# Seven-layer graph neural network with attention and sum aggregation over edges

A Trainium2 kernel in raw Bass, and a series of changes to it. Each change is traced through the code, then its result is given.

The kernel runs seven layers, each an edge phase over 52 groups of eight 128-edge tiles followed by a node phase over five chunks of 640 nodes. In the edge phase the Pool queue gathers source rows, and in attention layers also destination rows or scores, by indirect DMA into alternating buffers. The Tensor engine sums tiles through one-hot matrices in PSUM, and the Vector engine adds the sums into `acc` and `den` at register-held node offsets, scaling one column first in attention layers. The node phase normalises, applies bias, activation or layer norm, and writes the next layer's table, or after the last layer the output, to DRAM. Order between engines, and between a write and a later read on one engine, comes from explicit semaphores, most of whose wait values are computed from layer, group and chunk.

## The inputs

The reference program's inputs, by name, type and shape:

~~~text
x: float32 [3125, 256]
src: int32 [53125]
dst: int32 [53125]
edge_attr_3: float32 [53125, 3]
L0_gnn_W: float32 [256, 256]
L0_gnn_a_src: float32 [8, 32]
L0_gnn_a_dst: float32 [8, 32]
L0_gnn_edge_W: float32 [256, 3]
L0_gnn_edge_b: float32 [256]
L0_gnn_bias: float32 [256]
L1_gnn_W1l: float32 [256, 256]
L1_gnn_b1l: float32 [256]
L1_gnn_W1r: float32 [256, 256]
L1_gnn_W2l: float32 [256, 256]
L1_gnn_b2l: float32 [256]
L1_gnn_W2r: float32 [256, 256]
L1_gnn_W3l: float32 [256, 256]
L1_gnn_b3l: float32 [256]
L1_gnn_W3r: float32 [256, 256]
L2_gnn_W: float32 [256, 256]
L2_gnn_b: float32 [256]
L3_gnn_W0: float32 [256, 256]
L3_gnn_al0: float32 [4, 64]
L3_gnn_ar0: float32 [4, 64]
L3_gnn_b0: float32 [256]
L3_gnn_W1: float32 [256, 256]
L3_gnn_al1: float32 [4, 64]
L3_gnn_ar1: float32 [4, 64]
L3_gnn_b1: float32 [256]
~~~

## The kernel

This version passes the check below. Parts that the changes do not touch are left out, as marked.

~~~python
import concourse.bass as bass
from concourse import mybir
from contextlib import ExitStack
F32 = mybir.dt.float32
I32 = mybir.dt.int32
ALU = mybir.AluOpType
ACT = mybir.ActivationFunctionType
AX = mybir.AxisListType
N, E, D = 3125, 53125, 256
P = 128
FC = D // P
TILES = -(-E // P)
TILES += -TILES % 32
PAD_E = TILES * P
NPAD = -(-N // (5 * P)) * 5 * P
CH = 5 * P
NCH = NPAD // CH
SPLITS = [(0, 512), (512, CH - 512)]
WIDE = NPAD + P
BIG = 1.0e30
EPS = 1e-5
TW = D + 16
T = 8
NG = TILES // T
SLOTS = T + 1
LAYERS = [("gat_edge", 8, D + 16), ("sum", 0, D), ("sum", 0, D), ("sum", 0, D), ("sum", 0, D),
          ("gat", 4, D + 8), ("gat", 4, D + 8)]
NL = len(LAYERS)
ATT = [l for l in range(NL) if LAYERS[l][0] != "sum"]
LN_STAGES = [0, 3, 4, 6]
ROOT_STAGES = [0, 1, 2, 3]
DEN_STAGES = [0, 3, 5, 6]
FROM_ACT_STAGES = [3, 4, 5, 6]
LOADS = 23
LOADED = 16 * LOADS
CONSTS = 3 + 3 * 5
HALF_TILES = 16 * TILES // 2
DST_BEFORE = {0: 0, 5: 2 * NG, 6: 3 * NG}
TABLE_SEM = [16 * NCH * (s + max(0, s - 5)) for s in range(NL + 1)]
SEG_BEFORE = {0: 0, 5: 24 * NG, 6: 40 * NG}
def is_last(g):
    return isinstance(g, int) and g == NG - 1
def gnn_program(nc, a, out, stop):
    last_stage = NL - 1 if stop is None else stop
    ctx = ExitStack()
    with ctx:
        def sb(name, shape, dt=F32):
            return ctx.enter_context(nc.sbuf_tensor(name, shape, dt))
        def sem(name):
            return ctx.enter_context(nc.semaphore(name))
        xT = sb("xT", [P, FC, NPAD])
        rT = sb("rT", [P, FC, NPAD])
        acc = sb("acc", [P, FC, WIDE])
        den = sb("den", [9, WIDE])
        norm = sb("norm", [P, NPAD])
        w_table = [sb(f"w_table{s}", [P, FC, TW if s in (0, 5, 6) else D]) for s in range(NL)]
        w_root = {s: sb(f"w_root{s}", [P, FC, D]) for s in (1, 2, 3)}
        bias = sb("bias", [P, 7, FC])
        w_edge = sb("w_edge", [4, D])
        ident = sb("ident", [P, P])
        iota = sb("iota", [P, T * P])
        mean_w = sb("mean_w", [P, P])
        eps = sb("eps", [P, 1])
        one = sb("one", [1, 1])
        head_of = {8: sb("head_of8", [8, FC, P]), 4: sb("head_of4", [4, FC, P])}
        head_col = {8: sb("head_col8", [P, FC, 8]), 4: sb("head_col4", [P, FC, 4])}
        deg_row = sb("deg_row", [9, P])
        src_idx = sb("src_idx", [P, TILES], I32)
        dst_idx = sb("dst_idx", [P, TILES], I32)
        base = sb("base", [P, NG], I32)
# ... lines 71 to 109 left out
        ps = ctx.enter_context(nc.psum_tensor("ps", [P, 8, 512], F32))
# ... lines 111 to 120 left out
        ex_ps = [ps[:, 6 + p, 0:64] for p in range(2)]
        def wide(b):
            return ps[:, b:b + 2, :].rearrange("p b n -> p (b n)")
        tables = [nc.dram_tensor(f"table{l}", (NPAD, LAYERS[l][2]), F32, kind="Internal").ap() for l in range(NL)]
        scores = {l: nc.dram_tensor(f"scores{l}", (NPAD, 4), F32, kind="Internal").ap() for l in (5, 6)}
# ... lines 126 to 133 left out
        seg_free = sem("seg_free")
        enc_ready = sem("enc_ready")
        enc_free = sem("enc_free")
        tile_ready = sem("tile_ready")
        sum_ready = sem("sum_ready")
        added = sem("added")
        windows_done = sem("windows_done")
        more_ready = sem("more_ready")
        more_summed = sem("more_summed")
        more_added = sem("more_added")
        rescaled = sem("rescaled")
        al_ready = sem("al_ready")
        alT_ready = sem("alT_ready")
# ... lines 147 to 151 left out
        back_ready = sem("back_ready")
        ex_ready = sem("ex_ready")
        resc_ready = sem("resc_ready")
        resc_copied = sem("resc_copied")
        dve_step = sem("dve_step")
        act_step = sem("act_step")
        den_bc = sem("den_bc")
        v_ready = sem("v_ready")
        mean_ready = sem("mean_ready")
        c_ready = sem("c_ready")
        sq_ready = sem("sq_ready")
        var_ready = sem("var_ready")
        std_ready = sem("std_ready")
        to_act = sem("to_act")
        from_act = sem("from_act")
        st_ready = sem("st_ready")
        root_ready = sem("root_ready")
        root_out = sem("root_out")
        row_ready = sem("row_ready")
        row_out = sem("row_out")
        table_written = sem("table_written")
        tb_free = sem("tb_free")
        passed = sem("passed")
        built_pe = sem("built_pe")
        pool_step = sem("pool_step")
        out_written = sem("out_written")
        class Steps:
            def __init__(self, eng, s):
                self.eng, self.s, self.base, self.k, self.i, self.per = eng, s, 0, 0, 0, 0
            def enter(self, i, per):
                self.i, self.per, self.k = i, per, 0
            def leave(self, turns):
                assert self.k == self.per, (self.k, self.per)
                self.base += turns * self.per
                self.i, self.per, self.k = 0, 0, 0
            def done(self, ins):
                self.k += 1
                ins.then_inc(self.s, 1)
                return self.base + self.i * self.per + self.k
            def wait(self, at):
                self.eng.wait_ge(self.s, at)
            def then(self, ins):
                self.wait(self.done(ins))
            def flat(self):
                self.base += self.k
                self.k = 0
        n_edge_layers = last_stage + 1
        def wait_alone(eng, s, value):
            eng.wait_ge(s, value)
            eng.sem_inc(passed, 1)
# ... lines 202 to 216 left out
            def __init__(self, eng, name):
                self.eng, self.reg = eng, eng.alloc_register(name)
                eng.reg_mov(self.reg, 0)
            def now(self):
                return self.eng.snap(self.reg, min_val=0, max_val=NL * (NG + N // P + 1))
            def next(self):
                self.eng.reg_add(self.reg, self.reg, 1)
        def further_windows(eng, g, body):
            n = eng.value_load(windows[0:1, bass.ds(g, 1)], min_val=1, max_val=T)
            with eng.If(n > 1):
                with eng.Fori(1, n) as w:
                    body(w)
            eng.end_ifs()
        def store_tables(sp, s):
            last = s == last_stage
            with sp.Fori(0, NCH) as i:
# ... lines 233 to 238 left out
                else:
# ... lines 240 to 242 left out
                    if s + 1 in scores:
                        sp.dma_start(scores[s + 1][bass.ds(i * CH, CH), :].rearrange("(k p) w -> p k w", p=P),
                                     tb[:, :, D + 4:D + 8]).then_inc(table_written, 16)
                    sp.wait_ge(table_written, TABLE_SEM[s + 1] + (TABLE_SEM[s + 2] - TABLE_SEM[s + 1]) // NCH * (i + 1))
                    sp.sem_inc(tb_free, 1)
        def src_rows(l, par):
            W = LAYERS[l][2]
            return rows[:, par * T * TW:par * T * TW + T * W].rearrange("p (t w) -> p t w", t=T)
        def edge_pe(pe, l, turns):
            kind, H, W = LAYERS[l]
            mm = nc.tensor.matmul
            TH = T * H
            pe.wait_ge(row_out, 5 * NCH * (l + 1))
            def tile_sums(par, k):
                lhs = src_rows(l, par)[:, k, 0:D] if kind == "sum" else msg[:, k, :]
                for f in range(FC):
                    ins = mm(sum_ps[f], lhs[:, f * P:(f + 1) * P], onehot[:, k, :], start=k == 0, stop=k == T - 1)
                if kind != "sum":
                    ex = (ex8 if H == 8 else ex4)[:, par, k, :]
                    ins = mm(den_ps[0:ex.shape[-1], :], ex, onehot[:, k, :], start=k == 0, stop=k == T - 1)
                return ins
            def sums(g, par, k):
                pe.wait_ge(tile_ready, TILES * l + g * T + k + 1)
                ins = tile_sums(par, k)
                if k == T - 1:
                    ins.then_inc(sum_ready, 1)
                    def window(w):
                        pe.wait_ge(more_ready, turns.now() + 1)
                        for kk in range(T):
                            more = tile_sums(par, kk)
                        more.then_inc(more_summed, 1)
                        turns.next()
                    further_windows(pe, g, window)
            if kind == "sum":
                def step(g, h, par, _first):
                    pe.wait_ge(src_landed[par], HALF_TILES * l + (h + 1) * 16 * T)
                    for k in range(T):
                        sums(g, par, k)
# ... lines 281 to 283 left out
            def encode(g, h, par, half):
                pe.wait_ge(seg_landed[par], 48 * (h + 1))
                for q in range(2):
                    pe.wait_ge(enc_free, g * T // 2 + 2 * half + q + 1)
                    for j in range(2):
                        k = 4 * half + 2 * q + j
                        ins = mm(enc_ps[q][:, j, :], attr[:, par, k * P:(k + 1) * P], w_edge[:, :], start=True, stop=True)
                    ins.then_inc(enc_ready, 1)
            def step(g, h, par, first):
                n = ag + g + 1
                if kind == "gat_edge":
# ... lines 295 to 313 left out
                nc.tensor.transpose(back_ps[:, 0:TH], shifted[0:TH, :], ident[0:TH, 0:TH]).then_inc(back_ready, 1)
                wait_alone(pe, ex_ready, n)
                for f in range(FC):
                    mm(resc_ps[:, f:f + 1], head_of[H][:, f, :], rescale_e[0:H, :], start=True, stop=True)
                mm(resch_ps[0:H, :], ident[0:H, 0:H], rescale_e[0:H, :], start=True, stop=True).then_inc(resc_ready, 1)
                for k in range(T):
                    sums(g, par, k)
            group_loop(pe, step)
        def node_pe(pe, s):
# ... lines 323 to 325 left out
            if s >= 0:
                pe.wait_ge(added, NG * (s + 1) + 1)
                pe.wait_ge(windows_done, NG * (s + 1))
            with pe.Fori(0, NCH) as i:
                if s >= 0:
                    pe.wait_ge(row_out, 5 * cb + 5 * i)
                if s in ATT:
                    H = LAYERS[s][1]
                    for lo, n in SPLITS:
                        for f in range(FC):
                            ins = mm(wide(2 * f)[:, lo:lo + n], head_of[H][:, f, :], den[0:H, bass.ds(i * CH + lo, n)],
                                     start=True, stop=True)
                if s in (0, 3):
                    for lo, n in SPLITS:
                        ins = mm(wide(4)[:, lo:lo + n], deg_row[:, :], den[0:9, bass.ds(i * CH + lo, n)],
                                 start=True, stop=True)
                if s in DEN_STAGES:
                    ins.then_inc(den_bc, 1)
                if s in LN_STAGES:
                    lb = NCH * LN_STAGES.index(s)
                    for src, ready, done, b in ((v, v_ready, mean_ready, 0), (t, sq_ready, var_ready, 2)):
                        pe.wait_ge(ready, lb + i + 1)
                        for lo, n in SPLITS:
                            for f in range(FC):
                                ins = mm(wide(b)[:, lo:lo + n], mean_w[:, :], src[:, f, lo:lo + n],
                                         start=f == 0, stop=f == 1)
                        ins.then_inc(done, 1)
                pe.wait_ge(st_ready, cb + i + 1)
                x = st2 if s == 3 else st
# ... lines 355 to 370 left out
                    else:
                        w = LAYERS[s + 1][2]
                        for f in range(FC):
                            ins = mm(ps[:, b, 0:w], x[:, f, k * P:(k + 1) * P], w_table[s + 1][:, f, 0:w],
                                     start=f == 0, stop=f == 1)
                    ins.then_inc(row_ready, 1)
        def edge_act(act, l):
            H = LAYERS[l][1]
            TH = T * H
            def step(g, h, par, first):
                n = NG * ATT.index(l) + g + 1
                act.wait_ge(shift_ready, n)
                nc.scalar.activation(rescale_e[0:H, :], rescale[0:H, :], ACT.Exp)
                act.wait_ge(back_ready, n)
                nc.scalar.activation((ex8 if H == 8 else ex4)[:, par, :, 0:H],
                                     back_ps[:, 0:TH].rearrange("p (t h) -> p t h", h=H), ACT.Exp)
                nc.scalar.activation(ex_ps[par][:, 0:TH], back_ps[:, 0:TH], ACT.Exp).then_inc(ex_ready, 1)
                act.wait_ge(resc_ready, n)
                nc.scalar.activation(resc_f[par][:, :], resc_ps, ACT.Copy)
                nc.scalar.activation(resc_h[par][0:H, :], resch_ps[0:H, :], ACT.Copy).then_inc(resc_copied, 1)
            group_loop(act, step)
        def node_act(act, s):
            cb = NCH * (s + 1)
            last = s == last_stage
            with act.Fori(0, NCH) as i:
                cols = bass.ds(i * CH, CH)
                if s == -1:
                    nc.scalar.activation(st[:, :, :], xT[:, :, cols], ACT.Copy).then_inc(st_ready, 1)
                if s > 0:
                    act.wait_ge(to_act, NCH * (s - 1) + i + 1)
                if s == 3:
                    nc.scalar.activation(c[:, 1, :], c[:, 0, :], ACT.Sqrt).then_inc(from_act, 1)
                if s in (1, 2):
                    nc.scalar.activation(st[:, :, :], v[:, :, :], ACT.Relu).then_inc(st_ready, 1)
                if s == 4:
                    for f in range(FC):
                        ins = nc.scalar.activation(t[:, f, :], v[:, f, :], ACT.Relu, bias=bias[:, 4, f:f + 1])
                    ins.then_inc(from_act, 1)
                if s in (5, 6):
                    nc.scalar.activation(t[:, :, :], c[:, :, :], ACT.Exp).then_inc(from_act, 1)
                if s in LN_STAGES:
                    lb = NCH * LN_STAGES.index(s)
                    act.wait_ge(c_ready, lb + i + 1)
                    nc.scalar.activation(t[:, :, :], c[:, :, :], ACT.Square).then_inc(sq_ready, 1)
                    act.wait_ge(var_ready, lb + i + 1)
                    nc.scalar.activation(v[:, 0, :], wide(2)[:, 0:CH], ACT.Sqrt, bias=eps[:, :]).then_inc(std_ready, 1)
                if s in (0, 3, 4, 5) and not last:
                    act.wait_ge(st_ready, cb + i + 1)
                    nc.scalar.activation((rT if s == 5 else xT)[:, :, cols], st[:, :, :], ACT.Copy)
                if s in ROOT_STAGES and not last:
                    act.wait_ge(root_ready, NCH * ROOT_STAGES.index(s) + i + 1)
                    for f in range(FC):
                        if s < 3:
                            ins = nc.scalar.activation(rT[:, f, cols], wide(4 + 2 * f)[:, 0:CH], ACT.Identity,
                                                       bias=bias[:, s + 1, f:f + 1])
                        else:
                            ins = nc.scalar.activation(acc[:, f, cols], wide(4 + 2 * f)[:, 0:CH], ACT.Copy)
                w = D if last else LAYERS[s + 1][2]
                act.wait_ge(tb_free, cb + i + 1)
                for k in range(5):
                    act.wait_ge(row_ready, 5 * cb + 5 * i + k + 1)
                    nc.scalar.activation(tb[:, k, 0:w], ps[:, k % 4, 0:w], ACT.Copy).then_inc(row_out, 1)
        def edge_dve(dve, l, ch, turns):
            V = nc.vector
            kind, H, W = LAYERS[l]
            TH = T * H
            node_reg = dve.alloc_register(f"node{l}")
            def make_onehot(g, k, w=None):
                return V.tensor_scalar(onehot[:, k, :], iota[:, 0:P] if w is None else iota[:, bass.ds(w * P, P)],
                                       local[:, bass.ds(g * T + k, 1)], None, ALU.is_equal)
            def add_window(node):
                if kind != "sum":
                    nd = 9 if H == 8 else H
                    dwin = den[0:nd, bass.ds(node, P)]
                    V.tensor_tensor(dwin, dwin, den_ps[0:nd, :], ALU.add)
                win = acc[:, :, bass.ds(node, P)]
                return V.tensor_tensor(win, win, sums_ps, ALU.add)
            def rescale_node(g, par):
                node = V.value_load(base[0:1, bass.ds(g, 1)], min_val=0, max_val=N)
                dve.wait_ge(resc_copied, ag + g + 1)
                dve.wait_ge(added, NG * l + g + 1)
                col = acc[:, :, bass.ds(node, 1)]
                V.tensor_tensor(col, col, resc_f[par][:, :].unsqueeze(2), ALU.mult)
                dcol = den[0:H, bass.ds(node, 1)]
                V.tensor_tensor(dcol, dcol, resc_h[par][0:H, :], ALU.mult).then_inc(rescaled, 1)
            def add_group(g):
                node = V.value_load(base[0:1, bass.ds(g, 1)], min_val=0, max_val=N)
                dve.wait_ge(added, NG * l + g + 1)
                if kind != "sum":
                    dve.wait_ge(rescaled, NG * ATT.index(l) + g + 1)
                dve.wait_ge(sum_ready, NG * l + g + 1)
                add_window(node).then_inc(added, 1)
                def window(w):
                    for k in range(T):
                        ins = make_onehot(g, k, w)
                    ins.then_inc(more_ready, 1)
                    start = V.value_load(base[0:1, bass.ds(g, 1)], min_val=0, max_val=N)
                    dve.reg_mov(node_reg, start + w * P)
                    dve.wait_ge(more_summed, turns.now() + 1)
                    add_window(V.snap(node_reg, min_val=0, max_val=N)).then_inc(more_added, 1)
                    dve.wait_ge(more_added, turns.now() + 1)
                    turns.next()
                further_windows(dve, g, window)
                dve.sem_inc(windows_done, 1)
                if kind == "sum":
                    dve.sem_inc(rows_free, 1)
            if kind == "sum":
                def step(g, h, par, first):
                    for k in range(T):
                        make_onehot(g, k).then_inc(tile_ready, 1)
                    add_group(g)
                group_loop(dve, step)
                return
            ag = NG * ATT.index(l)
            grid = lambda x: x[:, 0:TH].rearrange("p (t h) -> p t h", h=H)
            row = lambda x, j: x[0:1, j * H * SLOTS:(j + 1) * H * SLOTS].rearrange("o (h t) -> o h t", h=H)
            def messages(g, par):
                dve.wait_ge(ex_ready, ag + g + 1)
                for k in range(T):
                    V.tensor_tensor(msg[:, k, :].rearrange("p (h d) -> p h d", h=H),
                                    src_rows(l, par)[:, k, 0:D].rearrange("p (h d) -> p h d", h=H),
                                    ex_ps[par][:, k * H:(k + 1) * H].unsqueeze(2).broadcast_to([P, H, D // H]),
                                    ALU.mult).then_inc(tile_ready, 1)
                dve.wait_ge(tile_ready, TILES * l + T * g + T)
                dve.sem_inc(rows_free, 1)
                rescale_node(g, par)
            def score_half(g, hf):
                dve.wait_ge(dst_landed[hf], 64 * (g + 1))
                products = []
                for q in range(2):
# ... lines 501 to 503 left out
                for q in range(2):
                    ch.wait(products[q])
                    dve.sem_inc(enc_free, 1)
                    red = V.tensor_reduce(grid(al)[:, 4 * hf + 2 * q:4 * hf + 2 * q + 2, :],
# ... lines 508 to 512 left out
            def step(g, h, par, first):
                n = ag + g + 1
                src = src_rows(l, par)
                dve.wait_ge(seg_landed[par], SEG_BEFORE[l] + (48 if H == 8 else 32) * (h + 1))
                d = dseg[0:TH, par, :]
                for j in range(2):
# ... lines 519 to 533 left out
                else:
                    dve.wait_ge(dst_landed[par], HALF_TILES * ATT.index(l) + (h + 1) * 16 * T)
                    dve.wait_ge(src_landed[par], HALF_TILES * l + (h + 1) * 16 * T)
                    ch.then(V.tensor_tensor(grid(al), dsmall[:, par, :, :], src[:, :, D:D + 4], ALU.add))
                    dve.sem_inc(drows_free, 1)
                dve.sem_inc(seg_free, 1)
                V.scalar_tensor_tensor(al3[:, 0:TH], al[:, 0:TH], 0.2, al[:, 0:TH], ALU.mult, ALU.max).then_inc(al_ready, 1)
                if not first:
                    add_group(g - 1)
                for k in range(T):
                    make_onehot(g, k)
                ch.wait(pens)
                dve.wait_ge(alT_ready, n)
                aT = alT_ps[0:TH, :]
                V.tensor_tensor_scan(fwd[0:TH, :], pen[0:TH, 0:P], aT, -BIG, ALU.add, ALU.max)
                V.tensor_tensor_scan(bwd[0:TH, ::-1], pen[0:TH, 1:P + 1][:, ::-1], aT[:, ::-1], -BIG, ALU.add,
                                     ALU.max).then_inc(scans_ready, 1)
                if kind == "gat_edge" and not is_last(g):
                    score_half(g + 1, 0)
# ... lines 553 to 555 left out
                HS = H * SLOTS
# ... lines 557 to 564 left out
                both_ways = ch.done(V.tensor_tensor(segmax[0:TH, :], fwd[0:TH, :], bwd[0:TH, :], ALU.max))
                ch.wait(both_ways)
                dve.wait_ge(carryT_ready, n)
                for pn, j in ((pen_first, 0), (pen_last, 1)):
# ... lines 569 to 578 left out
        def node_dve(dve, s, ch):
            V = nc.vector
            cb = NCH * (s + 1)
            last = s == last_stage
            dve.wait_ge(added, NG * (s + 1) + 1)
            both = lambda x: x.unsqueeze(1).broadcast_to([P, FC, CH])
            with dve.Fori(0, NCH) as i:
                ch.enter(i, NODE_STEPS[s])
                cols = bass.ds(i * CH, CH)
                dve.wait_ge(st_ready, cb + i)
                if s in ATT:
                    dve.wait_ge(den_bc, NCH * DEN_STAGES.index(s) + i + 1)
                    ch.then(V.tensor_scalar(t[:, :, :], ps[:, 0:4, :].rearrange("p (f b) n -> p f (b n)", f=FC)[:, :, 0:CH],
                                            1e-10 if s == 0 else 1e-30, None, ALU.max))
                    ch.then(V.reciprocal(t[:, :, :], t[:, :, :]))
                    ch.then(V.tensor_tensor(v[:, :, :], acc[:, :, cols], t[:, :, :], ALU.mult))
                    for f in range(FC):
                        ins = V.scalar_tensor_tensor(v[:, f, :], v[:, f, :], bias[:, s, f:f + 1],
                                                     (rT if s == 6 else xT)[:, f, cols], ALU.add, ALU.add)
                    if s == 0:
                        ch.then(V.tensor_scalar(c[:, 1, :], wide(4)[:, 0:CH], 1.0, None, ALU.max))
                        V.reciprocal(norm[:, cols], c[:, 1, :]).then_inc(v_ready, 1)
                    else:
                        ch.then(ins)
                        V.tensor_scalar(c[:, :, :], v[:, :, :], 0.0, None, ALU.min).then_inc(to_act, 1)
                        dve.wait_ge(from_act, NCH * FROM_ACT_STAGES.index(s) + i + 1)
                        if s == 5:
                            dve.wait_ge(row_out, 5 * cb + 5 * i)
                            V.scalar_tensor_tensor(st[:, :, :], t[:, :, :], -1.0, v[:, :, :], ALU.add, ALU.max).then_inc(st_ready, 1)
                        else:
                            ch.then(V.scalar_tensor_tensor(v[:, :, :], t[:, :, :], -1.0, v[:, :, :], ALU.add, ALU.max))
                            V.tensor_tensor(v[:, :, :], v[:, :, :], xT[:, :, cols], ALU.add).then_inc(v_ready, 1)
                elif s == 4:
                    V.tensor_tensor(v[:, :, :], acc[:, :, cols], both(norm[:, cols]), ALU.mult).then_inc(to_act, 1)
                    dve.wait_ge(from_act, NCH * FROM_ACT_STAGES.index(s) + i + 1)
                    V.tensor_tensor(v[:, :, :], t[:, :, :], xT[:, :, cols], ALU.add).then_inc(v_ready, 1)
                else:
                    if s == 3:
                        dve.wait_ge(den_bc, NCH * DEN_STAGES.index(s) + i + 1)
                        V.tensor_scalar(c[:, 0, :], wide(4)[:, 0:CH], 1.0, None, ALU.add).then_inc(to_act, 1)
                    ch.then(V.tensor_tensor(v[:, :, :], acc[:, :, cols], both(norm[:, cols]), ALU.mult))
                    ins = V.tensor_tensor(v[:, :, :], v[:, :, :], rT[:, :, cols], ALU.add)
# ... lines 621 to 623 left out
                    else:
                        ch.then(ins)
                        V.tensor_tensor(v[:, :, :], v[:, :, :], xT[:, :, cols], ALU.add).then_inc(v_ready, 1)
                        wait_alone(dve, from_act, i + 1)
                        norm_at = ch.done(V.reciprocal(norm[:, cols], c[:, 1, :]))
                if s in LN_STAGES:
                    lb = NCH * LN_STAGES.index(s)
                    dve.wait_ge(mean_ready, lb + i + 1)
                    if s == 3:
                        ch.wait(norm_at)
                    V.tensor_tensor(c[:, :, :], v[:, :, :], both(wide(0)[:, 0:CH]), ALU.subtract).then_inc(c_ready, 1)
                    dve.wait_ge(std_ready, lb + i + 1)
                    ch.then(V.reciprocal(v[:, 1, :], v[:, 0, :]))
                    dve.wait_ge(row_out, 5 * cb + 5 * i)
                    ins = V.tensor_tensor(st[:, :, :], c[:, :, :], both(v[:, 1, :]), ALU.mult)
                    if s == 3:
                        ch.then(ins)
                        ins = V.tensor_tensor(st2[:, :, :], st[:, :, :], both(norm[:, cols]), ALU.mult)
                    ins.then_inc(st_ready, 1)
                ch.leave(NCH)
            if not last:
                if s != 3:
                    V.memset(acc[:, :, :], 0.0)
                if s + 1 in ATT:
                    V.memset(den[:, :], 0.0)
        block = ctx.enter_context(nc.Block())
        @block.sync
        def _(sp):
            n_loads = [0]
            def load(dst, src):
                n_loads[0] += 1
                sp.dma_start(dst, src).then_inc(loaded, 16)
            load(xT[:, :, :], a["xT"].rearrange("(f p) n -> p f n", p=P))
            load(src_idx[:, :], a["src_idx"])
            load(dst_idx[:, :], a["dst_idx"])
            load(base[:, :], a["base_row"].partition_broadcast(P))
            load(last[:, :], a["last_row"])
            load(bias[:, :, :], a["biases"].rearrange("p (l f) -> p l f", f=FC))
            for s in range(NL):
                load(w_table[s][:, :, 0:D], a[f"w_table{s}"].rearrange("(k p) o -> p k o", p=P))
            for s in w_root:
                load(w_root[s][:, :, :], a[f"w_root{s}"].rearrange("(k p) o -> p k o", p=P))
            load(w_edge[:, :], a["w_edge"])
            for n, s in enumerate((0, 5, 6)):
                load(part[n][:, :, 0:D], a[f"w_out{s}"].rearrange("(k p) i -> p k i", p=P))
                load(part[n][:, 0, D:D + 4], a[f"score_cols{s}"])
            assert n_loads[0] * 16 == LOADED, n_loads
            for l in ATT:
                if l >= n_edge_layers:
                    break
                kind, H, _ = LAYERS[l]
                def seg(g, h, par, _first, l=l, kind=kind, H=H):
                    sp.wait_ge(seg_free, NG * ATT.index(l) + g + 1)
                    sp.dma_start(dseg[0:T * H, par, :], a[f"dst_seg{H}"][bass.ds(T * H * g, T * H), :]).then_inc(seg_landed[par], 16)
                    sp.dma_start(marks[0:1, par, 0:2 * H * SLOTS], a[f"dst_mark{H}"][bass.ds(g, 1), :]).then_inc(seg_landed[par], 16)
                    if kind == "gat_edge":
                        sp.dma_start(attr[:, par, :], a["attrT"][:, bass.ds(T * P * g, T * P)]).then_inc(seg_landed[par], 16)
                if l == 0:
                    store_tables(sp, -1)
                    group_loop(sp, seg)
                    for s in range(0, min(4, last_stage) + 1):
                        store_tables(sp, s)
                else:
                    group_loop(sp, seg)
                    store_tables(sp, l)
        @block.gpsimd
        def _(pool):
            one_left = Steps(pool, consts)
            one_left.then(nc.gpsimd.memset(ident[:, :], 0.0))
            one_left.then(nc.gpsimd.affine_select(out=ident[:, :], in_=ident[:, :], compare_op=ALU.not_equal, fill=1.0,
                                                  base=0, pattern=[[-1, P]], channel_multiplier=1))
            one_left.then(nc.gpsimd.iota(iota[:, :], pattern=[[1, T * P]], base=0, channel_multiplier=0,
                                         allow_small_or_imprecise_dtypes=True))
            def band(x, pattern, base, mult, width, base2=None):
                one_left.then(nc.gpsimd.memset(x, 1.0))
                one_left.then(nc.gpsimd.affine_select(out=x, in_=x, compare_op=ALU.is_ge, fill=0.0,
                                                      base=base, pattern=pattern, channel_multiplier=mult))
                one_left.then(nc.gpsimd.affine_select(out=x, in_=x, compare_op=ALU.is_ge, fill=0.0, base=width - 1 - base,
                                                      pattern=[[-s, n] for s, n in pattern], channel_multiplier=-mult))
            for H in (8, 4):
                band(head_of[H][:, :, :], [[P, FC], [1, P]], 0, -(D // H), D // H)
                band(head_col[H][:, :, :], [[P, FC], [-(D // H), H]], 0, 1, D // H)
            band(deg_row[:, :], [[0, P]], -8, 1, 1)
            assert one_left.k == CONSTS
            pool.sem_inc(rows_free, 2)
            pool.sem_inc(drows_free, 2)
            pool.sem_inc(seg_free, 2)
            pool.sem_inc(enc_free, 2)
            pool.sem_inc(tb_free, 1)
            pool.wait_ge(loaded, LOADED)
            ring = Steps(pool, pool_step)
            for l in range(n_edge_layers):
                kind = LAYERS[l][0]
                pool.wait_ge(table_written, TABLE_SEM[l + 1])
                def gather(g, h, par, _first, l=l, kind=kind):
                    if kind != "sum":
                        wait_alone(pool, drows_free, 2 * g + 1 if kind == "gat_edge" else DST_BEFORE[l] + g + 1)
                        at = ring.done(nc.gpsimd.tensor_copy(dst_now[:, par, 0:T], dst_idx[:, bass.ds(g * T, T)]))
                        wait_alone(pool, pool_step, at)
                        for k in range(T):
                            if kind == "gat_edge":
                                if k == 4:
                                    wait_alone(pool, drows_free, 2 * g + 2)
                                pool.indirect_dma_start(
                                    drows[:, k // 4, k % 4, :], None, tables[l][:, :],
                                    bass.IndirectOffsetOnAxis(ap=dst_now[:, par, k:k + 1], axis=0)).then_inc(dst_landed[k // 4], 16)
                            else:
                                pool.indirect_dma_start(
                                    dsmall[:, par, k, :], None, scores[l][:, :],
                                    bass.IndirectOffsetOnAxis(ap=dst_now[:, par, k:k + 1], axis=0)).then_inc(dst_landed[par], 16)
                    pool.wait_ge(rows_free, NG * l + g + 1)
                    at = ring.done(nc.gpsimd.tensor_copy(src_now[:, par, 0:T], src_idx[:, bass.ds(g * T, T)]))
                    wait_alone(pool, pool_step, at)
                    for k in range(T):
                        pool.indirect_dma_start(
                            src_rows(l, par)[:, k, :], None, tables[l][:, :],
                            bass.IndirectOffsetOnAxis(ap=src_now[:, par, k:k + 1], axis=0)).then_inc(src_landed[par], 16)
                group_loop(pool, gather, per=2 if kind != "sum" else 1, chain=ring)
        @block.tensor
        def _(pe):
            mm = nc.tensor.matmul
            pe.wait_ge(loaded, LOADED)
            pe.wait_ge(consts, CONSTS)
            pe.wait_ge(built, 1)
            for n, (s, cols) in enumerate(((0, 16), (5, 8), (6, 8))):
                for m in range(FC):
                    for k in range(FC):
                        ins = mm(ps[:, 3 * m + n, 0:cols], part[n][:, k, m * P:(m + 1) * P],
                                 st[:, k, n * 16:n * 16 + cols], start=k == 0, stop=k == 1)
            ins.then_inc(built_pe, 1)
            pe.wait_ge(built, 2)
            turns = Turns(pe, "pe_turns")
            node_pe(pe, -1)
            for l in range(n_edge_layers):
                edge_pe(pe, l, turns)
                node_pe(pe, l)
        @block.scalar
        def _(act):
            act.wait_ge(loaded, LOADED)
            act.wait_ge(built, 2)
            node_act(act, -1)
            for l in range(n_edge_layers):
                if LAYERS[l][0] != "sum":
                    edge_act(act, l)
                node_act(act, l)
        @block.vector
        def _(dve):
            V = nc.vector
            ch = Steps(dve, dve_step)
            dve.sem_inc(added, 1)
            V.memset(mean_w[:, :], 1.0 / D)
            V.memset(eps[:, :], EPS)
            V.memset(one[:, :], 1.0)
            V.memset(ex8[:, :, :, 8:9], 1.0)
            V.memset(den[:, :], 0.0)
            V.memset(acc[:, :, :], 0.0)
            V.memset(st[:, :, 0:48], 0.0)
            dve.wait_ge(loaded, LOADED)
            dve.wait_ge(consts, CONSTS)
            by_group = lambda x: x[:, :].rearrange("p (g t) -> p g t", t=T)
            V.tensor_tensor(by_group(local), by_group(dst_idx), base[:, :].unsqueeze(2).broadcast_to([P, NG, T]), ALU.subtract)
            ch.then(V.tensor_tensor(windows[:, :], last[:, :], base[0:1, :], ALU.subtract))
            ch.then(V.tensor_scalar(windows[:, :], windows[:, :], 7, None, ALU.arith_shift_right))
            ch.then(V.tensor_scalar(windows[:, :], windows[:, :], 1.0, None, ALU.add))
            for n, H in enumerate((8, 4, 4)):
                for j in range(2):
                    for k in range(FC):
                        ins = V.tensor_scalar(st[:, k, 16 * n + j * H:16 * n + (j + 1) * H], head_col[H][:, k, :],
                                              part[n][:, 0, D + 2 * j + k:D + 2 * j + k + 1], None, ALU.mult)
            ins.then_inc(built, 1)
            dve.wait_ge(built_pe, 1)
            for n, (s, cols) in enumerate(((0, 16), (5, 8), (6, 8))):
                for m in range(FC):
                    ins = V.tensor_copy(w_table[s][:, m, D:D + cols], ps[:, 3 * m + n, 0:cols])
            ins.then_inc(built, 1)
            turns = Turns(dve, "dve_turns")
            ch.flat()
            for l in range(n_edge_layers):
                dve.wait_ge(row_out, 5 * NCH * (l + 1))
                edge_dve(dve, l, ch, turns)
                node_dve(dve, l, ch)
CHAIN_STEPS = {"gat_edge": 16, "gat": 8}
NODE_STEPS = {0: 5, 1: 1, 2: 1, 3: 5, 4: 1, 5: 4, 6: 6}
INS = (["xT", "src_idx", "dst_idx", "base_row", "biases", "w_edge", "attrT"] + [f"w_table{s}" for s in range(NL)]
       + ["w_root1", "w_root2", "w_root3"] + [f"{n}{s}" for s in (0, 5, 6) for n in ("w_out", "score_cols")]
       + ["dst_seg8", "dst_seg4", "dst_mark8", "dst_mark4", "last_row"])
def lay_out(x, src, dst, edge_attr_3, **w):
    import numpy as np
    x, src, dst = np.asarray(x), np.asarray(src), np.asarray(dst)
# ... lines 813 to 823 left out
    for H in (8, 4):
        o[f"dst_seg{H}"] = np.repeat(seg, H, axis=0)
        o[f"dst_mark{H}"] = np.stack([np.concatenate([np.tile(m[g * T:g * T + T + 1], H) for m in (ends, starts)])
# ... lines 827 to 831 left out
    A = {k: np.asarray(z) for k, z in w.items()}
# ... lines 833 to 839 left out
        o[f"w_root{s}"] = A["L1_gnn_" + n].T
    o["w_table5"], o["w_table6"] = A["L3_gnn_W0"], A["L3_gnn_W1"]
    o["w_out0"], o["w_out5"], o["w_out6"] = A["L0_gnn_W"], A["L3_gnn_W0"].T, A["L3_gnn_W1"].T
    for s, p, q in ((0, "L0_gnn_a_src", "L0_gnn_a_dst"), (5, "L3_gnn_al0", "L3_gnn_ar0"), (6, "L3_gnn_al1", "L3_gnn_ar1")):
        o[f"score_cols{s}"] = np.concatenate([A[p].reshape(FC, P), A[q].reshape(FC, P)]).T
    return o
STOP = None
def kernel(**inputs):
    import numpy as np
    import concourse.bacc as bacc
    from concourse.bass_utils import run_bass_kernel_spmd
    nc = bacc.Bacc("TRN2", target_bir_lowering=False, num_devices=1)
    o = lay_out(**inputs)
    arrays, args = {}, {}
    for name in INS:
        arr = np.ascontiguousarray(o[name])
        arrays[f"in_{name}"] = arr
        args[name] = nc.dram_tensor(f"in_{name}", arr.shape, mybir.dt.from_np(arr.dtype), kind="ExternalInput").ap()
    out = nc.dram_tensor("out_x", (NPAD, D), F32, kind="ExternalOutput").ap()
    gnn_program(nc, args, out, STOP)
    r = run_bass_kernel_spmd(nc, [arrays], core_ids=[0])
    return r.results[0]["out_x"][:N]
~~~

## The check

Each version is built for the chip and then run in the instruction-level simulator with its race detector on. The run must end, and the outputs must be finite and agree with the reference within bounds. A version can fail by a data race (a PSUM bank conflict among them), a semaphore race, a deadlock, NaN or inf, wrong values, a read of memory that it has not written, or a refusal by the build. The simulator fills memory that was never written with NaN and refuses most reads of bytes that still belong to an earlier tile.

## Change 1, to the kernel above

~~~diff
--- before.py
+++ after.py
@@ -716,25 +716,24 @@
                 kind = LAYERS[l][0]
                 pool.wait_ge(table_written, TABLE_SEM[l + 1])
                 def gather(g, h, par, _first, l=l, kind=kind):
-                    if kind != "sum":
-                        wait_alone(pool, drows_free, 2 * g + 1 if kind == "gat_edge" else DST_BEFORE[l] + g + 1)
-                        at = ring.done(nc.gpsimd.tensor_copy(dst_now[:, par, 0:T], dst_idx[:, bass.ds(g * T, T)]))
-                        wait_alone(pool, pool_step, at)
-                        for k in range(T):
-                            if kind == "gat_edge":
-                                if k == 4:
-                                    wait_alone(pool, drows_free, 2 * g + 2)
-                                pool.indirect_dma_start(
-                                    drows[:, k // 4, k % 4, :], None, tables[l][:, :],
-                                    bass.IndirectOffsetOnAxis(ap=dst_now[:, par, k:k + 1], axis=0)).then_inc(dst_landed[k // 4], 16)
-                            else:
-                                pool.indirect_dma_start(
-                                    dsmall[:, par, k, :], None, scores[l][:, :],
-                                    bass.IndirectOffsetOnAxis(ap=dst_now[:, par, k:k + 1], axis=0)).then_inc(dst_landed[par], 16)
                     pool.wait_ge(rows_free, NG * l + g + 1)
                     at = ring.done(nc.gpsimd.tensor_copy(src_now[:, par, 0:T], src_idx[:, bass.ds(g * T, T)]))
+                    if kind != "sum":
+                        at = ring.done(nc.gpsimd.tensor_copy(dst_now[:, par, 0:T], dst_idx[:, bass.ds(g * T, T)]))
                     wait_alone(pool, pool_step, at)
+                    if kind == "gat":
+                        wait_alone(pool, drows_free, DST_BEFORE[l] + g + 1)
                     for k in range(T):
+                        if kind == "gat_edge":
+                            if k % 4 == 0:
+                                wait_alone(pool, drows_free, 2 * g + k // 4 + 1)
+                            pool.indirect_dma_start(
+                                drows[:, k // 4, k % 4, :], None, tables[l][:, :],
+                                bass.IndirectOffsetOnAxis(ap=dst_now[:, par, k:k + 1], axis=0)).then_inc(dst_landed[k // 4], 16)
+                        elif kind == "gat":
+                            pool.indirect_dma_start(
+                                dsmall[:, par, k, :], None, scores[l][:, :],
+                                bass.IndirectOffsetOnAxis(ap=dst_now[:, par, k:k + 1], axis=0)).then_inc(dst_landed[par], 16)
                         pool.indirect_dma_start(
                             src_rows(l, par)[:, k, :], None, tables[l][:, :],
                             bass.IndirectOffsetOnAxis(ap=src_now[:, par, k:k + 1], axis=0)).then_inc(src_landed[par], 16)
~~~

In the Pool engine's gather, this change moves the rows_free wait and the src_now copy ahead of the destination work, waits once for both index copies, and interleaves destination with source gathers tile by tile. Two things are to be checked: whether dst_now is overwritten only after the gathers that read it have finished, and whether the new order of rows_free and drows_free waits always lets the Vector engine advance.

`dst_now[:, par, 0:T]` has two parities, so the copy for group g overwrites the indices of group g - 2. It now stands behind `pool.wait_ge(rows_free, NG * l + g + 1)`. `rows_free` starts at 2 and gains one per group, so this needs `messages` of group g - 2. That call waits for `ex_ready`, which descends from scores computed after the group's `dst_landed` waits: 64 per half in layer 0, four gathers of 16. The gathers reading those indices have landed. Both copies raise `pool_step`, so waiting for the second count covers both, and `per=2` still matches.

The one new dependency is that destination gathers of group g + 1 need `rows_free` from `messages` of group g - 1. In step g, `score_half(g + 1, 0)` follows `add_group(g - 1)`, which waits for `rescaled` of group g - 1. Only `rescale_node`, after the `rows_free` increment in `messages`, raises that. The Vector engine therefore releases the rows before it asks for these gathers; in layers 5 and 6 it asks for them later still, in step g + 1. Source gathers already followed the `drows_free` waits, and groups 0 and 1 use the initial 2, so no circle closes.

Verdict: it passes the check.

Result: the version passed the check.

## Change 2, to the kernel above

~~~diff
--- before.py
+++ after.py
@@ -447,6 +447,7 @@
                 return V.tensor_tensor(win, win, sums_ps, ALU.add)
             def rescale_node(g, par):
                 node = V.value_load(base[0:1, bass.ds(g, 1)], min_val=0, max_val=N)
+                dve.wait_ge(ex_ready, ag + g + 1)
                 dve.wait_ge(resc_copied, ag + g + 1)
                 dve.wait_ge(added, NG * l + g + 1)
                 col = acc[:, :, bass.ds(node, 1)]
@@ -485,7 +486,7 @@
             grid = lambda x: x[:, 0:TH].rearrange("p (t h) -> p t h", h=H)
             row = lambda x, j: x[0:1, j * H * SLOTS:(j + 1) * H * SLOTS].rearrange("o (h t) -> o h t", h=H)
             def messages(g, par):
-                dve.wait_ge(ex_ready, ag + g + 1)
+                rescale_node(g, par)
                 for k in range(T):
                     V.tensor_tensor(msg[:, k, :].rearrange("p (h d) -> p h d", h=H),
                                     src_rows(l, par)[:, k, 0:D].rearrange("p (h d) -> p h d", h=H),
~~~

This change puts a rescale_node call at the head of messages in place of its ex_ready wait, adds that wait inside rescale_node, and leaves the other lines alone. Two things are to be checked: whether the multiplications in messages still read ex_ps only after ex_ready, and whether each group scales its columns of acc and den exactly once, with rescaled counting accordingly.

`messages` now opens with `rescale_node(g, par)`, whose first wait is `dve.wait_ge(ex_ready, ag + g + 1)`. The multiplications that read `ex_ps[par]` come later in the same instruction stream, so they still run after `ex_ready`.

`messages` also keeps its closing `rescale_node(g, par)`, so each group raises `rescaled` twice. NG is 416 / 8 = 52. In layer 0, `add_group(g)` waits for `rescaled` at g + 1, but for group 51 the count is already 102 before either call, against 52 asked. Step g adds group g - 1, so group 51 is added after its own `messages`. There the `tile_ready` wait covers the eight multiplications, and the second rescale follows it. In `add_group`, `added` concerns group 50, `sum_ready` follows the multiplications, and `rescaled` has passed.

`add_window` then reads `dwin`, which contains the `den` column written by the second `dcol` product. The Trainium skill's VectorE page says the DRAIN does not make a same-engine read-after-write safe, so this is a race on `den`. Scaling twice also squares the factor, but that shows only when outputs are compared.

Verdict: it fails with a data race.

Result: the version failed with a data race.

~~~text
RaceCondition: Single-core race (core 0)
READ(den) without proper synchronization with prior op WRITE(den) which is DVE instruction #2941, but this READ is only synchronized with DVE instructions through #2939.
Prior Instruction I-6831 : DVE TensorTensor out=[dt.float32@den_set:R[DVE_tmp_6832][[3328, 8], [1, 1]]] in=[dt.float32@den_set:R[DVE_tmp_6832][[3328, 8], [1, 1]], dt.float32@resc_h1_set:[[1, 8], [1, 1]]] op=AluOpType.mult  update:S[rescaled]++1
Current Instruction I-6846 : DVE TensorTensor out=[dt.float32@den_set:R[DVE_tmp_6849][[3328, 9], [1, 128]]] in=[dt.float32@den_set:R[DVE_tmp_6849][[3328, 9], [1, 128]], dt.float32@ps_set+2048:[[4096, 9], [1, 128]]] op=AluOpType.add 
~~~

## Change 3, to the kernel above

~~~diff
--- before.py
+++ after.py
@@ -396,6 +396,9 @@
                 cols = bass.ds(i * CH, CH)
                 if s == -1:
                     nc.scalar.activation(st[:, :, :], xT[:, :, cols], ACT.Copy).then_inc(st_ready, 1)
+                if s == 0:
+                    act.wait_ge(v_ready, i + 1)
+                    nc.scalar.activation(norm[:, cols], wide(4)[:, 0:CH], ACT.Copy)
                 if s > 0:
                     act.wait_ge(to_act, NCH * (s - 1) + i + 1)
                 if s == 3:
~~~

This change makes the Scalar engine, in stage 0, wait for v_ready and then copy wide(4) into the current columns of norm. Two things are to be checked: whether the copy is ordered against the Vector engine's write of norm and the Tensor engine's next write of wide(4), and whether norm leaves stage 0 holding the factor by which the later stages multiply.

In stage 0 the Vector engine ends each chunk's first part with `V.reciprocal(norm[:, cols], c[:, 1, :]).then_inc(v_ready, 1)`. Stage 0 is the first to raise `v_ready`, once per chunk, so the new `act.wait_ge(v_ready, i + 1)` passes only after that write of `norm`. Before the Tensor engine goes past `pe.wait_ge(st_ready, cb + i + 1)`, the Vector engine must see `std_ready`, raised by a Sqrt that stands behind the copy on the Scalar engine. The PSUM page of the Trainium skill calls that queue strict FIFO. The mean and variance matmuls write `wide(0)` and `wide(2)`, other banks, so the copy is ordered on both sides.

`wide(4)` holds `deg_row` times `den`, which picks row 8. That row sums the ones in `ex8[:, :, :, 8:9]`, so it is the raw in-degree. The Vector engine stored 1 / max(degree, 1) in `norm`, and the copy then replaces it with the degree itself.

Stages 1, 2 and 3 multiply `acc` by `both(norm[:, cols])` before stage 3 rewrites `norm`. A node of degree 17 is scaled by 17 instead of 1/17, a factor of 289, so the outputs are wrong.

Verdict: it gives wrong values.

Result: the version gave wrong values.

~~~text
output 0 (3125, 256): relative error 1.105e+00 (under 2e-2 is asked for); farthest at (1267, 118): -0.9071201086044312 for 4.459212303161621
~~~
